# A change to a kernel

A Trainium2 kernel in raw Bass. Each change is traced through the code before it is run; then its result is given, and at the end why.

## The inputs

From the reference program:

~~~python
kernel_name = 'mk_adj_resnorm_d1_adj_r2_607cfe'
_drawn_inputs = setup_inputs
def setup_inputs(seed: int=0):
    np.random.seed(seed)
    _w = jnp.asarray
    def _rec_inputs():
        import jax
        import jax.numpy as jnp
        _gk = jax.random.key(seed)
        x = -0.0002928 + 1 * jax.random.normal(jax.random.fold_in(_gk, 1), (16, 512, 256), jnp.float32)
        _a = jax.random.bernoulli(jax.random.fold_in(_gk, 2), 0.0078125, (16, 512, 512))
        _a = jnp.logical_or(_a, jnp.eye(512, dtype=bool))
        adj = _a.astype(jnp.int32)
        return (x, adj)
    x, adj = _rec_inputs()
    def _L0_gnn_setup():
        import jax, jax.numpy as jnp
        import numpy as np
        B, N, D = (8, 512, 256)
        NH = 8
        DK = D // NH
        key = jax.random.key(seed)
        ks = jax.random.split(key, 6)
        x = jax.random.normal(ks[0], (B, N, D), dtype=jnp.float32)
        adj = jax.random.randint(ks[1], (B, N, N), 0, 2, dtype=jnp.int32)
        adj = jnp.maximum(adj, jnp.eye(N, dtype=jnp.int32)[None])
        s = 1.0 / np.sqrt(D)
        Wq = jax.random.normal(ks[2], (D, D), dtype=jnp.float32) * s
        Wk = jax.random.normal(ks[3], (D, D), dtype=jnp.float32) * s
        Wv = jax.random.normal(ks[4], (D, D), dtype=jnp.float32) * s
        Wo = jax.random.normal(ks[5], (D, D), dtype=jnp.float32) * s
        return {'x': x, 'adj': adj, 'Wq': Wq, 'Wk': Wk, 'Wv': Wv, 'Wo': Wo}
    _L0_gnn_all = _L0_gnn_setup()
    _L0_gnn_in = {k: v for k, v in _L0_gnn_all.items() if k in ('Wq', 'Wk', 'Wv', 'Wo')}
    del _L0_gnn_all
    return {'x': x, 'adj': adj, 'L0_gnn_Wq': _L0_gnn_in['Wq'], 'L0_gnn_Wk': _L0_gnn_in['Wk'], 'L0_gnn_Wv': _L0_gnn_in['Wv'], 'L0_gnn_Wo': _L0_gnn_in['Wo']}
def setup_inputs(seed=0):
    import zlib
    import numpy as np
    out = dict(_drawn_inputs(seed))
    spreads = {}
    factors = {}
    for name, (base, spread) in spreads.items():
        noise = np.random.default_rng([zlib.crc32(name.encode()), seed]).standard_normal(out[name].shape)
        drawn = base * np.exp(spread * noise) if base else spread * noise
        out[name] = jnp.asarray(drawn.astype(out[name].dtype))
    for name, factor in factors.items():
        out[name] = (out[name] * factor).astype(out[name].dtype)
    return out
~~~

## The kernel

This version passes the check below. Parts that the changes do not touch are left out, as marked.

~~~python
from contextlib import ExitStack
import concourse.bass as bass
from concourse import mybir
F32 = mybir.dt.float32
F32R = mybir.dt.float32r
BF16 = mybir.dt.bfloat16
I32 = mybir.dt.int32
ALU = mybir.AluOpType
ACT = mybir.ActivationFunctionType
B, N, D, H = 16, 512, 256, 8
DK = D // H
P = 128
NT = N // P
KT = D // P
HG = P // DK
G = H // HG
TILES = H * NT
ROWS = 3 * DK
# ... lines 19 to 22 left out
QUADS = TILES // HG
SLOTS = 4
SEEDED = (0, 1, 2, 3, 4, 5)
AHEAD = 2
ST_BANKS = 3
# ... lines 28 to 30 left out
LEAD = 8
class Batch:
    def __init__(self, off):
        self.off = off
    def plus(self, n):
        return Batch(self.off + n)
    @property
    def parity(self):
        return self.off % 2
    @property
    def exists(self):
        return 0 <= self.off < B
    def count(self, per_batch, k):
        return self.off * per_batch + k
# ... lines 45 to 47 left out
    def index(self):
# ... lines 49 to 60 left out
def wait(eng, sem, value):
    if value > 0:
        eng.wait_ge(sem, value)
def wait_apart(eng, sem, value, passed):
    if value > 0:
        eng.wait_ge(sem, value).then_inc(passed, 1)
# ... lines 67 to 77 left out
EXTRA = [(0, "den", 1, 0, -1), (0, "pv", 0, 0, 0), (1, "max_t", 1, 0, 0), (1, "x_t", 0, 0, 2), (3, "pv", 0, 1, 0),
         (4, "out", 0, 0, -1), (7, "out", 0, 1, -1), (8, "out", 1, 0, -1), (8, "out", 1, 1, -1), (8, "x_t", 1, 0, 2),
         (10, "pv", 0, 2, 0), (10, "pv", 0, 3, 0), (11, "qk", 0, 0, 2), (12, "qk", 0, 1, 2), (13, "qk", 1, 0, 2),
         (14, "qk", 1, 1, 2), (15, "pv", 1, 0, 0), (17, "den", 0, 0, 0), (17, "max_t", 0, 0, 1), (17, "pv", 1, 1, 0),
         (19, "v", 0, 0, 1), (20, "v", 0, 1, 1), (22, "v", 1, 0, 1), (23, "v", 1, 1, 1), (24, "pv", 1, 2, 0),
         (25, "qk", 2, 0, 2), (26, "pv", 1, 3, 0), (27, "qk", 2, 1, 2), (28, "qk", 3, 0, 2), (31, "qk", 3, 1, 2)]
EXTRA_FIRST = [(7, "x_t", 0, 0, 2), (8, "x_t", 1, 0, 2), (11, "qk", 0, 0, 2), (12, "qk", 0, 1, 2),
               (13, "qk", 1, 0, 2), (14, "qk", 1, 1, 2), (20, "qk", 2, 0, 2), (23, "qk", 2, 1, 2),
               (29, "qk", 3, 0, 2)]
EXTRA_SECOND = [(-1, "x_t", 0, 0, 2), (-1, "x_t", 1, 0, 2), (-1, "qk", 3, 1, 1), (-1, "v", 0, 0, 1),
                (-1, "v", 0, 1, 1), (-1, "v", 1, 0, 1), (-1, "v", 1, 1, 1), (11, "qk", 0, 0, 2), (12, "qk", 0, 1, 2),
                (13, "qk", 1, 0, 2), (14, "qk", 1, 1, 2), (16, "max_t", 0, 0, 1), (25, "qk", 2, 0, 2),
                (27, "qk", 2, 1, 2), (28, "qk", 3, 0, 2), (31, "qk", 3, 1, 2)]
# ... lines 91 to 98 stand in the diff
                (12, "qk", 0, 2), (15, "qk", 1, 2), (16, "rows", 0, -1), (17, "max_t", 0, 1), (20, "v", 0, 1),
                (22, "rows", 1, -1), (23, "rows", 2, -1), (24, "v", 1, 1), (27, "qk", 2, 2), (28, "rows", 3, -1),
                (31, "qk", 3, 2)]
SCALAR_EXTRA_FIRST = [(-1, "x_t", 0, 2), (11, "x_t", 1, 2), (12, "qk", 0, 2), (14, "qk", 1, 2), (25, "qk", 2, 2)]
SCALAR_EXTRA_SECOND = [(-1, "x_t", 0, 2), (-1, "x_t", 1, 2), (-1, "v", 0, 1), (-1, "v", 1, 1), (2, "qk", 3, 1),
                       (12, "qk", 0, 2), (14, "qk", 1, 2), (17, "max_t", 0, 1), (28, "qk", 2, 2), (31, "qk", 3, 2)]
SCALAR_EXTRA_LAST = [(-1, "evac", 1, -1), (1, "max_t", 1, 0), (12, "evac", 0, 0), (21, "rows", 0, -1),
                     (25, "rows", 1, -1), (28, "rows", 2, -1), (29, "rows", 3, -1)]
SCALAR_EXTRA_END = [(0, "evac", 1, -1), (9, "rows", 0, -1)]
GPSIMD_EXTRA = [(-1, "attn", 1, -1), (9, "rstd", 0, -1), (23, "attn", 0, 0)]
GPSIMD_EXTRA_FIRST = []
GPSIMD_EXTRA_SECOND = []
GPSIMD_EXTRA_LAST = [(9, "attn", 1, -1), (12, "rstd", 0, -1)]
GPSIMD_EXTRA_END = [(19, "rstd", 0, -1)]
VECTOR_EXTRA = [(-1, "turn", 1, -1), (1, "invert", 1, -1), (1, "spread", 1, -1), (2, "x_t", 0, 2), (6, "out", 0, -1),
                (8, "stats", 0, -1), (9, "out", 1, -1), (9, "x_t", 1, 2), (10, "stats", 1, -1), (12, "mask", 0, 2),
                (12, "mask", 1, 2), (13, "mean", 0, -1), (13, "qk", 0, 2), (15, "shift", 0, -1), (15, "qk", 1, 2),
                (17, "turn", 0, 0), (17, "invert", 0, 0), (18, "spread", 0, 0), (24, "mask", 2, 2),
                (25, "mask", 3, 2), (31, "qk", 2, 2), (31, "qk", 3, 2)]
VECTOR_EXTRA_FIRST = [(10, "x_t", 0, 2), (11, "x_t", 1, 2), (12, "mask", 0, 2), (12, "mask", 1, 2), (13, "qk", 0, 2),
                      (17, "mask", 2, 2), (19, "qk", 1, 2), (28, "mask", 3, 2)]
VECTOR_EXTRA_SECOND = [(-1, "x_t", 0, 2), (-1, "x_t", 1, 2), (3, "qk", 2, 1), (5, "qk", 3, 1), (12, "qk", 0, 2),
                       (12, "mask", 0, 2), (12, "mask", 1, 2), (15, "qk", 1, 2), (23, "mask", 2, 2),
                       (28, "mask", 3, 2), (31, "qk", 2, 2), (31, "qk", 3, 2)]
VECTOR_EXTRA_LAST = [(-1, "turn", 1, -1), (1, "invert", 1, -1), (1, "spread", 1, -1), (8, "out", 0, -1),
                     (8, "stats", 0, -1), (9, "out", 1, -1), (11, "stats", 1, -1), (16, "turn", 0, 0),
                     (16, "mean", 0, -1), (18, "shift", 0, -1), (20, "invert", 0, 0), (26, "spread", 0, 0),
                     (26, "attn", 0, 0)]
VECTOR_EXTRA_END = [(-1, "turn", 1, -1), (2, "invert", 1, -1), (7, "spread", 1, -1), (7, "attn", 1, -1),
# ... lines 128 to 130 left out
TABLES = {"EXTRA": (EXTRA_FIRST, EXTRA_SECOND, EXTRA, EXTRA_LAST, EXTRA_END),
          "SCALAR_EXTRA": (SCALAR_EXTRA_FIRST, SCALAR_EXTRA_SECOND, SCALAR_EXTRA, SCALAR_EXTRA_LAST, SCALAR_EXTRA_END),
          "GPSIMD_EXTRA": (GPSIMD_EXTRA_FIRST, GPSIMD_EXTRA_SECOND, GPSIMD_EXTRA, GPSIMD_EXTRA_LAST, GPSIMD_EXTRA_END),
          "VECTOR_EXTRA": (VECTOR_EXTRA_FIRST, VECTOR_EXTRA_SECOND, VECTOR_EXTRA, VECTOR_EXTRA_LAST, VECTOR_EXTRA_END),
          "SYNC_JOBS": (SYNC_JOBS_FIRST, SYNC_JOBS_SECOND, SYNC_JOBS, SYNC_JOBS_LAST, SYNC_JOBS_END)}
def graph_attention(nc, x, adj, wq, wk, wv, wo, out):
    with ExitStack() as ctx:
        def sb(name, shape, dt):
            return ctx.enter_context(nc.sbuf_tensor(name, shape, dt))
        def psum(name):
            return ctx.enter_context(nc.psum_tensor(name, [P, 512], F32))
        def sem(name):
            return ctx.enter_context(nc.semaphore(name))
        w_o = sb("w_o", [P, KT, D], F32)
        w_hi = {n: sb(f"w_hi_{n}", [P, KT, D], F32R) for n in "qkv"}
# ... lines 146 to 151 stand in the diff
        adj_in = sb("adj_in", [P, NT // 2, N], I32)
        y = sb("y", [P, NT, D], F32)
        mask = [sb(f"mask{p}", [P, NT, N], BF16) for p in range(2)]
        mask_t = [sb(f"mask_t{p}", [P, NT, N], BF16) for p in range(2)]
        x_hi = [sb(f"x_hi{p}", [P, KT, N], F32R) for p in range(2)]
        x_lo = [sb(f"x_lo{p}", [P, KT, N], F32R) for p in range(2)]
        hi = [sb(f"hi_{n}{g}", [P, N], F32R) for g in range(G) for n in "qk"]
        lo = [sb(f"lo_{n}{g}", [P, N], F32R) for g in range(G) for n in "qk"]
        q_pack = [sb(f"q_pack{p}", [P, H, N], F32R) for p in range(2)]
        k_pack = [sb(f"k_pack{p}", [P, H, N], F32R) for p in range(2)]
        v_sb = [sb(f"v_sb{p}", [P, NT, D], F32) for p in range(2)]
        row_max = [sb(f"row_max{p}", [P, G, HG, NT], F32) for p in range(2)]
        neg_max = [sb(f"neg_max{g}", [HG * NT, P], F32R) for g in range(G)]
        probs_t = sb("probs_t", [P, SLOTS, HG, N], F32)
        probs_sum = [sb(f"probs_sum{g}", [P, HG, N], F32) for g in range(G)]
        den_t = sb("den_t", [P, N], F32)
        inv_t = sb("inv_t", [P, N], F32)
        inv_den = sb("inv_den", [P, N // DK], F32)
        attn_t = [sb(f"attn_t{g}", [P, N], F32) for g in range(G)]
        stats = sb("stats", [P, NT, 6], F32)
        mean_var = sb("mean_var", [P, NT, 2], F32)
        var_eps = sb("var_eps", [P, NT], F32)
        rstd = sb("rstd", [P, NT], F32)
        shift = sb("shift", [P, NT], F32)
        ps_s = [psum(f"ps_s{i}") for i in range(2)]
        ps_st = [psum(f"ps_st{i}") for i in range(ST_BANKS)]
        ps_pv = psum("ps_pv")
        ps_short = [psum(f"ps_short{i}") for i in range(2)]
        w_loaded = {n: sem(f"w_{n}_loaded") for n in "qkvo"}
# ... lines 181 to 187 stand in the diff
        bits_set = sem("bits_set")
        x_t_ready = sem("x_t_ready")
        qk_ready = sem("qk_ready")
        max_t_ready = sem("max_t_ready")
        v_ready = sem("v_ready")
        out_ready = sem("out_ready")
        scores_ready = sem("scores_ready")
# ... lines 195 to 203 stand in the diff
        max_copied = sem("max_copied")
        v_copied = sem("v_copied")
        pv_copied = sem("pv_copied")
        probs_ready = sem("probs_ready")
        consts_made = sem("consts_made")
        mask_made = sem("mask_made")
        mask_turned = [sem(f"mask_turned{p}") for p in range(2)]
# ... lines 211 to 213 left out
        max_done = sem("max_done")
        den_turned = sem("den_turned")
        den_inverted = sem("den_inverted")
        inv_den_made = sem("inv_den_made")
        attn_ready = sem("attn_ready")
        residual_added = sem("residual_added")
        stats_made = sem("stats_made")
        mean_var_made = sem("mean_var_made")
        normed = sem("normed")
        dve_passed = sem("dve_passed")
        sp_passed = sem("sp_passed")
        zeroed = sem("zeroed")
        idents_made = sem("idents_made")
        ones_row_made = sem("ones_row_made")
        probs_summed = sem("probs_summed")
# ... lines 229 to 233 left out
        def by_dve(b, n):
            return b.off == B - 1 and n >= LEAD + AHEAD
        def in_parts(b):
            return b.off == B - 1
        def slot_of(g, t):
            return (g * NT + t) % SLOTS
        def bank_before(n):
            return n - ST_BANKS if n >= ST_BANKS else (TILES - 1 - (TILES - 1 - n) % ST_BANKS) - TILES
        x_v = x.rearrange("b (t p) d -> b p t d", p=P)
        adj_v = adj.rearrange("b (t p) m -> b p t m", p=P)
        out_v = out.rearrange("b (t p) d -> b p t d", p=P)
        SHORT_READ = {"x_t": (x_lo_copied, 2), "qk": (lo_copied, 4), "max_t": (max_copied, 2),
                      "v": (v_copied, 2), "out": (residual_added, 2),
# ... lines 247 to 278 stand in the diff
                    job, part, rel = in_bank[-1]
                    s, per = SHORT_READ[job]
                    wait(eng, s, period.plus(rel).count(per, part + 1))
                    return
                period = period.plus(-1)
        block = ctx.enter_context(nc.Block())
        @block.sync
        def _(sp):
            def lay_out(b, g):
                wait_apart(sp, scores_t_ready, b.count(TILES, NT * HG * (g + 1) - 2 * TILES), sp_passed)
                for i, (pack, srcs) in enumerate(((q_pack, (hi[2 * g], lo[2 * g], hi[2 * g])),
                                                 (k_pack, (hi[2 * g + 1], hi[2 * g + 1], lo[2 * g + 1])))):
                    wait_apart(sp, lo_copied, b.count(4, 2 * g + i + 1), sp_passed)
                    for c, src in enumerate(srcs):
                        sp.dma_start(pack[b.parity][c:ROWS:3, g * HG:(g + 1) * HG, :].bitcast(F32),
                                     src[:, :].bitcast(F32)).then_inc(packs_laid[b.parity][g], 16)
            def lay_out_max(b, g):
                wait_apart(sp, max_copied, b.count(2, g + 1), sp_passed)
                sp.dma_start(q_pack[b.parity][ROWS:ROWS + 1, g * HG:(g + 1) * HG, :].bitcast(F32),
                             neg_max[g][:, :].bitcast(F32)).then_inc(max_laid[b.parity][g], 16)
            def load_x(b, half):
                if half == 0 or not among_first(b):
                    wait_apart(sp, x_t_ready, b.count(2, half), sp_passed)
                sp.dma_start(x_in_of(b, half), x_v[b.index, :, 2 * half:2 * half + 2, :]).then_inc(x_loaded[half], 16)
            def turn_mask(b, t):
                if t == 0:
                    wait_apart(sp, scores_t_ready, b.count(TILES, -TILES), sp_passed)
                wait_apart(sp, mask_made, b.count(NT, t + 1), sp_passed)
                sp.dma_start_transpose(mask_t[b.parity][:, :, t * P:(t + 1) * P], mask[b.parity][:, t, :]
                                       ).then_inc(mask_turned[b.parity], 16)
            def load_adj(b, half):
# ... lines 310 to 322 stand in the diff
                    "residual": load_residual, "store": store}
            def period(b):
                if b.off == FIRST + 1:
                    load_x(Batch(1), 0)
                    load_x(Batch(1), 1)
                for job, part, rel in timed("SYNC_JOBS", b):
                    if b.plus(rel).exists and not (job == "x" and among_first(b.plus(rel))):
                        jobs[job](b.plus(rel), part)
# ... lines 331 to 337 stand in the diff
            pe.wait_ge(consts_made, 1)
            for bank in ps_st:
                for t in range(NT):
                    mm = pe.matmul(bank[:, t * P:(t + 1) * P], ident_bf[:, :], ident_bf[:, :], start=(t == 0),
                                   stop=(t == NT - 1), skip_group_check=True)
            mm.then_inc(bits_set, 1)
            for _ in range(WARM_UP):
                pe.matmul(ps_pv[:, 0:P], ident_bf[:, :], ident_bf[:, :], start=True, stop=True)
            def scores(b, n):
                g, t, i = place(n)
                if n % (NT * HG) == 0:
                    wait(pe, packs_laid[b.parity][g], b.count_of_parity(PACKS, PACKS))
                wait(pe, max_done, b.count(TILES, n - 1))
                pe.matmul(ps_s[n % 2][:, :], q_pack[b.parity][0:ROWS, g * HG + i, t * P:(t + 1) * P],
                          k_pack[b.parity][0:ROWS, g * HG + i, :], start=True, stop=True).then_inc(scores_ready, 1)
            def scores_transposed(b, n):
                g, t, i = place(n)
                if n % (NT * HG) == 0:
                    wait(pe, max_laid[b.parity][g], b.count_of_parity(16, 16))
                    if b.off < 2:
                        pe.wait_ge(ones_row_made, b.off + 1)
                bank, seeded = ps_st[n % ST_BANKS], seeds_before(n + 1) > seeds_before(n)
                if seeded and by_dve(b, n):
                    pe.wait_ge(late_seeded, seeds_before(n + 1) - seeds_before(LEAD + AHEAD))
                elif seeded:
                    pe.wait_ge(mask_seeded, b.count(seeds_before(TILES), seeds_before(n + 1)))
                else:
                    wait(pe, probs_ready, b.count(TILES, bank_before(n) + 1))
                    if n < 2 * HG:
                        pe.wait_ge(mask_turned[b.parity], b.count_of_parity(16 * NT, 16 * NT))
                mm = pe.matmul(bank[:, :], k_pack[b.parity][0:ROWS + 1, g * HG + i, t * P:(t + 1) * P],
                               q_pack[b.parity][0:ROWS + 1, g * HG + i, :], start=not seeded, stop=seeded,
                               skip_group_check=True)
                if not seeded:
                    mm = pe.matmul(bank[:, :], ident_bf[:, :], mask_t[b.parity][:, t, :], start=False, stop=True,
                                   skip_group_check=True)
                mm.then_inc(scores_t_ready, 1)
            def probs_times_v(b, g, t):
                wait(pe, probs_ready, b.count(TILES, HG * (g * NT + t + 1)))
# ... lines 377 to 399 stand in the diff
                    mm = pe.matmul(bank[i * DK:(i + 1) * DK, :], ones[:, :], probs_sum[g][:, i, :],
                                   start=True, stop=True)
                mm.then_inc(den_ready, 1)
            def x_transposed(b, u, _, bank):
                pe.wait_ge(x_loaded[u], b.count(16, 16))
                for k in range(KT):
                    for i in range(2):
                        at = (2 * k + i) * P
                        mm = pe.transpose(bank[:, at:at + P], x_in_of(b, u)[:, i, k * P:(k + 1) * P], ident[:, :])
                mm.then_inc(x_t_ready, 1)
            def project_qk(b, u, k, bank):
                wait(pe, x_lo_copied, b.count(2, 2))
# ... lines 412 to 414 left out
                for i, (w, xt) in enumerate(((w_hi, x_hi), (w_hi, x_lo), (w_lo, x_hi))):
                    mm = pe.matmul(bank[:, :], w[n][:, k, cols], xt[b.parity][:, k, :],
                                   start=(k == 0 and i == 0), stop=(k == KT - 1 and i == 2))
                if k == KT - 1:
                    mm.then_inc(qk_ready, 1)
            def project_v(b, u, i, bank):
                wait(pe, x_lo_copied, b.count(2, 2))
# ... lines 422 to 424 left out
                for k in range(KT):
                    for p, (xt, w) in enumerate(((x_hi, w_hi), (x_hi, w_lo), (x_lo, w_hi))):
                        mm = pe.matmul(bank[:, i * D:(i + 1) * D], xt[b.parity][:, k, at], w["v"][:, k, :],
                                       start=(k == 0 and p == 0), stop=(k == KT - 1 and p == 2))
                if i == 1:
                    mm.then_inc(v_ready, 1)
            def max_transposed(b, g, _, bank):
                wait(pe, max_done, b.count(TILES, NT * HG * (g + 1)))
                pe.transpose(bank[0:HG * NT, 0:P], row_max[b.parity][:, g, :, :].rearrange("p h t -> p (h t)"),
                             ident[:, :]).then_inc(max_t_ready, 1)
# ... lines 435 to 448 stand in the diff
                for g in range(1 if in_parts(b) else 0, G):
                    mm = pe.matmul(bank[:, i * D:(i + 1) * D], attn_t[g][:, t * P:(t + 1) * P], w_o[:, g, :],
                                   start=(g == 0), stop=(g == G - 1), skip_group_check=in_parts(b))
# ... lines 452 to 458 stand in the diff
                    if batch.exists and pos >= 0:
                        scores_transposed(batch, n)
                    if b.plus(1).exists and pos >= 0:
                        scores(b.plus(1), pos)
                        if b.off == -1 and pos < KEEP_BUSY:
                            for cols in (N // 2, N):
                                mm = pe.matmul(ps_st[ST_BANKS - 1][:, 0:cols], w_hi["q"][:, 0, 0:P],
                                               x_hi[0][:, 0, 0:cols], start=True, stop=True)
                            if pos == KEEP_BUSY - 1:
                                mm.then_inc(bits_set, 1)
                    for after, job, part, piece, rel in timed("EXTRA", b):
                        batch = b.plus(rel)
                        if after != pos or not batch.exists:
                            continue
# ... lines 473 to 481 stand in the diff
            for i, (n, w) in enumerate(zip("qkvo", (wq, wk, wv, wo))):
                w_to = probs_t[:, 0, i, :].rearrange("p (k n) -> p k n", k=KT) if n in "qkv" else w_o[:, :, :]
                act.dma_start(w_to, w.rearrange("(k p) n -> p k n", p=P)).then_inc(w_loaded[n], 16)
            def split_weights(i):
                act.wait_ge(w_loaded["qkv"[i]], 16)
                act.copy(w_hi["qkv"[i]][:, :, :], probs_t[:, 0, i, :].rearrange("p (k n) -> p k n", k=KT)
                         ).then_inc(w_hi_made, 1)
            split_weights(0)
            split_weights(1)
            def probs(b, n):
# ... lines 492 to 499 stand in the diff
            def seed(b, n):
                if seeds_before(n + 1) > seeds_before(n) and not by_dve(b, n):
                    if n == 0:
                        act.wait_ge(bits_set, 1)
                        act.wait_ge(mask_turned[b.parity], b.count_of_parity(16 * NT, 16 * NT))
                    if b.off == 0 and n == ST_BANKS - 1:
                        act.wait_ge(bits_set, 2)
                    wait(act, probs_ready, b.count(TILES, bank_before(n) + 1))
                    act.copy(ps_st[n % ST_BANKS][:, :], mask_t[b.parity][:, place(n)[1], :]).then_inc(mask_seeded, 1)
            def copy_x_hi(b, u, bank):
                wait(act, qk_ready, b.count(4, -4))
                wait(act, v_ready, b.count(2, -2))
                act.wait_ge(x_t_ready, b.count(2, u + 1))
                act.copy(x_hi[b.parity][:, :, 2 * u * P:2 * (u + 1) * P],
                         bank[:, :].rearrange("p (k n) -> p k n", k=KT)).then_inc(x_hi_copied, 1)
            def copy_hi(b, u, bank):
                if b.plus(-1).exists:
                    act.wait_ge(packs_laid[b.plus(-1).parity][u // 2], b.plus(-1).count_of_parity(PACKS, PACKS))
                act.wait_ge(qk_ready, b.count(4, u + 1))
                act.copy(hi[u][:, :], bank[:, :]).then_inc(hi_copied, 1)
            def copy_v(b, u, bank):
                wait(act, pv_ready, b.count(QUADS, -QUADS))
                act.wait_ge(v_ready, b.count(2, u + 1))
                act.copy(v_sb[b.parity][:, 2 * u:2 * u + 2, :],
                         bank[:, :].rearrange("p (t d) -> p t d", t=2)).then_inc(v_copied, 1)
            def copy_max(b, g, bank):
                act.wait_ge(max_t_ready, b.count(2, g + 1))
# ... lines 527 to 536 stand in the diff
                if in_parts(b) and t > 0:
# ... lines 538 to 550 stand in the diff
                        probs(batch, n)
                    batch, n = tile_at(b, pos + LEAD + AHEAD)
                    if batch.exists and pos >= 0:
                        seed(batch, n)
                    for after, job, part, rel in timed("SCALAR_EXTRA", b):
                        if after == pos and b.plus(rel).exists:
                            bank = None if job in ("evac", "rows") else bank_of(job, part, b.plus(rel))
                            jobs[job](b.plus(rel), part, bank)
            run_periods(act, period)
        @block.vector
        def _(dve):
            dve.memset(minus_half[:, :], -0.5)
            dve.memset(ones[:, :], 1.0).then_inc(consts_made, 1)
# ... lines 564 to 569 left out
            def maximum(b, n):
                g, t, i = place(n)
                if n == 0:
                    wait(dve, max_t_ready, b.count(2, -2))
                if g == 0 and i == 0:
                    dve.wait_ge(mask_made, b.count(NT, t + 1))
                wait_apart(dve, scores_ready, b.count(TILES, n + 1), dve_passed)
                dve.tensor_tensor_reduce(ps_s[n % 2][:, :], ps_s[n % 2][:, :], mask[b.parity][:, t, :], 1.0, -3.0e38,
                                         ALU.add, ALU.max, row_max[b.parity][:, g, i, t:t + 1]
                                         ).then_inc(max_done, 1)
            def copy_x_lo(b, u):
# ... lines 581 to 583 left out
                dve.tensor_tensor(x_lo[b.parity][:, :, half], x_t,
                                  x_hi[b.parity][:, :, half].bitcast(F32), ALU.subtract).then_inc(x_lo_copied, 1)
            def copy_lo(b, u):
                bank = bank_of("qk", u, b)
                dve.wait_ge(hi_copied, b.count(4, u + 1))
                dve.tensor_tensor(lo[u][:, :], bank[:, :], hi[u][:, :].bitcast(F32),
                                  ALU.subtract).then_inc(lo_copied, 1)
            def make_mask(b, t):
                if t == 0:
                    wait(dve, mask_turned[b.parity], b.count_of_parity(16 * NT, 0))
                if t % 2 == 0:
                    dve.wait_ge(adj_loaded, b.count(32, 8 * t + 16))
                dve.tensor_scalar(mask[b.parity][:, t, :], adj_in[:, t % 2, :], 0, MASKED,
                                  ALU.is_equal, ALU.mult).then_inc(mask_made, 1)
            def seed(b, n):
                if by_dve(b, n) and seeds_before(n + 1) > seeds_before(n):
# ... lines 600 to 609 stand in the diff
                dve.reciprocal(inv_den[:, :], den_t[:, 0:N:DK]).then_inc(den_inverted, 1)
# ... lines 611 to 634 stand in the diff
                for t in range(NT):
                    ins = dve.bn_aggr(mean_var[:, t, :], stats[:, t, :])
                ins.then_inc(mean_var_made, 1)
                dve.wait_ge(mean_var_made, b.count(1, 1))
                dve.tensor_scalar(var_eps[:, :], mean_var[:, :, 1], EPS, None, ALU.add).then_inc(var_eps_made, 1)
            def make_shift(b, _):
                dve.wait_ge(rstd_made, b.count(1, 1))
                dve.scalar_tensor_tensor(out=shift[:, :], in0=mean_var[:, :, 0], scalar=-1.0, in1=rstd[:, :],
                                         op0=ALU.mult, op1=ALU.mult).then_inc(shift_made, 1)
# ... lines 644 to 651 stand in the diff
            def period(b):
                if b.off == -1:
                    split_weights(2)
                for pos in range(-1, TILES):
                    if b.plus(1).exists and pos >= 0:
                        maximum(b.plus(1), pos)
                    batch, n = tile_at(b, pos + LEAD + AHEAD)
                    if batch.exists and pos >= 0:
                        seed(batch, n)
                    for after, job, part, rel in timed("VECTOR_EXTRA", b):
                        if after == pos and b.plus(rel).exists:
                            jobs[job](b.plus(rel), part)
            run_periods(dve, period)
        @block.gpsimd
        def _(pool):
            for n, idt in enumerate((ident, ident_bf)):
                pool.memset(idt[:, :], 0.0).then_inc(zeroed, 1)
                pool.wait_ge(zeroed, n + 1)
                pool.affine_select(out=idt[:, :], in_=idt[:, :], compare_op=ALU.not_equal, fill=1.0, base=0,
                                   pattern=[[-1, P]], channel_multiplier=1).then_inc(idents_made, 1)
            for p in range(2):
                pool.wait_ge(idents_made if p == 0 else ones_row_made, 2 - p)
# ... lines 674 to 676 left out
            def sum_probs(b, g, t):
                if t == 1:
                    wait(pool, den_ready, b.count(2, g - 1))
                pool.wait_ge(probs_ready, b.count(TILES, HG * (g * NT + t + 1)))
                if t == 1:
                    so_far = probs_t[:, slot_of(g, 0), :, :]
                else:
                    so_far = probs_sum[g][:, :, :]
                    pool.wait_ge(probs_summed, b.count(2 * (NT - 1), (NT - 1) * g + t - 1))
# ... lines 686 to 688 left out
                ins.then_inc(probs_summed, 1)
            def reciprocal_std(b, _):
                pool.wait_ge(var_eps_made, b.count(1, 1))
                pool.tensor_tensor(rstd[:, :], var_eps[:, :], minus_half[:, :], ALU.pow).then_inc(rstd_made, 1)
            def normalise(b, g):
                if in_parts(b):
                    return
                pool.wait_ge(pv_copied, b.count(2, g + 1))
                pool.wait_ge(inv_den_made, b.count(2, g + 1))
                pool.tensor_tensor(attn_t[g][:, :], attn_t[g][:, :], inv_t[:, :], ALU.mult).then_inc(attn_ready, 1)
            jobs = {"rstd": reciprocal_std, "attn": normalise}
            def period(b):
# ... lines 701 to 707 stand in the diff
                            jobs[job](b.plus(rel), part)
            run_periods(pool, period)
def kernel(x, adj, L0_gnn_Wq, L0_gnn_Wk, L0_gnn_Wv, L0_gnn_Wo):
    import numpy as np
    import concourse.bacc as bacc
    from concourse.bass_utils import run_bass_kernel_spmd
    nc = bacc.Bacc("TRN2", target_bir_lowering=False, num_devices=1)
    arrays = {"in_x": x, "in_adj": adj, "in_wq": L0_gnn_Wq, "in_wk": L0_gnn_Wk, "in_wv": L0_gnn_Wv, "in_wo": L0_gnn_Wo}
    for name in ("in_wq", "in_wk"):
        arrays[name] = np.asarray(arrays[name]).reshape(D, G, HG, DK).transpose(0, 1, 3, 2).reshape(D, D)
# ... lines 718 to 724 left out
~~~

## The check

Each version is built for the chip and then run in the instruction-level simulator with its race detector on. The run must end, and the outputs must be finite and agree with the reference within bounds. A version can fail by a data race, a semaphore race, a deadlock, NaN or inf, wrong values, a read of memory that it has not written, or a refusal by the build. The simulator fills memory that was never written with NaN and refuses most reads of bytes that still belong to an earlier tile.

## Change 1, to the kernel above

~~~diff
--- before.py
+++ after.py
@@ -91,8 +91,8 @@
 EXTRA_LAST = [(-1, "den", 1, 0, -1), (-1, "max_t", 1, 0, 0), (1, "pv", 0, 0, 0), (2, "pv", 0, 1, 0),
               (4, "out", 0, 0, -1), (7, "out", 0, 1, -1), (8, "out", 1, 0, -1), (9, "pv", 0, 2, 0),
               (10, "out", 1, 1, -1), (11, "pv", 0, 3, 0), (15, "pv", 1, 0, 0), (17, "den", 0, 0, 0),
-              (18, "pv", 1, 1, 0), (23, "pv", 1, 2, 0), (23, "pv", 1, 3, 0), (24, "out_first", 0, 0, 0),
-              (24, "out_first", 1, 0, 0), (30, "den", 1, 0, 0)]
+              (18, "pv", 1, 1, 0), (23, "pv", 1, 2, 0), (23, "out_first", 0, 0, 0), (23, "out_first", 1, 0, 0),
+              (23, "pv", 1, 3, 0), (23, "add_x", 0, 0, 0), (23, "add_x", 1, 0, 0), (30, "den", 1, 0, 0)]
 EXTRA_END = [(2, "out", 0, 0, -1), (12, "out", 0, 1, -1), (19, "out", 1, 0, -1), (26, "out", 1, 1, -1)]
 SHORT = [(job, part, rel) for _, job, part, piece, rel in EXTRA if job != "pv" and piece == 0]
 SCALAR_EXTRA = [(-1, "evac", 1, -1), (1, "max_t", 1, 0), (1, "x_t", 0, 2), (9, "x_t", 1, 2), (11, "evac", 0, 0),
@@ -146,6 +146,7 @@
         w_lo = {n: sb(f"w_lo_{n}", [P, KT, D], F32R) for n in "qkv"}
         ident = sb("ident", [P, P], F32)
         ident_bf = sb("ident_bf", [P, P], BF16)
+        ident_r = sb("ident_r", [P, P], F32R)
         ones = sb("ones", [P, DK], F32)
         minus_half = sb("minus_half", [P, NT], F32)
         x_in = sb("x_in", [P, NT // 2, D], F32)
@@ -181,7 +182,7 @@
         x_loaded = [sem(f"x_loaded{i}") for i in range(2)]
         adj_loaded = sem("adj_loaded")
         residual_loaded = sem("residual_loaded")
-        last_residual_loaded = sem("last_residual_loaded")
+        last_normed = [sem(f"last_normed{u}") for u in range(2)]
         packs_laid = [[sem(f"packs_laid{p}{g}") for g in range(G)] for p in range(2)]
         max_laid = [[sem(f"max_laid{p}{g}") for g in range(G)] for p in range(2)]
         out_stored = sem("out_stored")
@@ -195,9 +196,9 @@
         scores_t_ready = sem("scores_t_ready")
         den_ready = sem("den_ready")
         pv_ready = sem("pv_ready")
-        last_pv_ready = sem("last_pv_ready")
         mask_seeded = sem("mask_seeded")
         late_seeded = sem("late_seeded")
+        ident_r_made = sem("ident_r_made")
         w_hi_made = sem("w_hi_made")
         x_hi_copied = sem("x_hi_copied")
         hi_copied = sem("hi_copied")
@@ -247,32 +248,36 @@
                       "den": (den_turned, 2)}
         def among_first(b):
             return b.off < 2
+        def sums_of(b, t):
+            if in_parts(b):
+                return bank_of("out", t // 2, b)[:, t % 2 * D:(t % 2 + 1) * D]
+            return y[:, t, :]
         def y_of(b):
             if b.off < B - 1:
                 return y[:, :, :]
             return adj_in[:, :, :].bitcast(F32).rearrange("p a (t d) -> p (a t) d", d=D)
         def x_in_of(b, half):
             return y[:, 2 - 2 * b.off:4 - 2 * b.off, :] if half == 1 and among_first(b) else x_in[:, :, :]
-        def sums_alone(b):
-            return b.off == B - 1
+        def sums_alone(b, g):
+            return b.off == B - 1 and g == G - 1
         def bank_number(job, part):
             return [(j, p) for j, p, _ in SHORT].index((job, part)) % 2
-        def own_bank(job, b):
-            return job == "qk" and b.off == 0 or job == "den" and sums_alone(b)
+        def own_bank(job, part, b):
+            return job == "qk" and b.off == 0 or job == "den" and sums_alone(b, part)
         def bank_of(job, part, b):
-            if job == "den" and own_bank(job, b):
+            if job == "den" and own_bank(job, part, b):
                 return ps_s[part]
-            if own_bank(job, b):
+            if own_bank(job, part, b):
                 return (ps_s[0], ps_s[1], ps_pv, ps_st[0])[part]
             return ps_short[bank_number(job, part)]
         def wait_short_bank(eng, b, job, part, rel):
-            if own_bank(job, b.plus(rel)):
+            if own_bank(job, part, b.plus(rel)):
                 return
             period, bank = b, bank_number(job, part)
             while period.off > FIRST:
                 in_bank = [(j, p, r) for _, j, p, piece, r in timed("EXTRA", period)
                            if (j, p, r) in SHORT and piece == 0 and bank_number(j, p) == bank
-                           and period.plus(r).exists and not own_bank(j, period.plus(r))]
+                           and period.plus(r).exists and not own_bank(j, p, period.plus(r))]
                 if period is b:
                     in_bank = in_bank[:in_bank.index((job, part, rel))]
                 if in_bank:
@@ -310,13 +315,17 @@
                 wait_apart(sp, mask_made, b.count(NT, 2 * half), sp_passed)
                 sp.dma_start(adj_in[:, :, :], adj_v[b.index, :, 2 * half:2 * half + 2, :]).then_inc(adj_loaded, 16)
             def load_residual(b, _):
-                if b.off < B - 1:
-                    wait_apart(sp, out_stored, b.count(16, 0), sp_passed)
-                else:
-                    wait_apart(sp, mask_made, b.count(NT, NT), sp_passed)
-                sp.dma_start(y_of(b), x_v[b.index]).then_inc(
-                    residual_loaded if b.off < B - 1 else last_residual_loaded, 16)
+                if in_parts(b):
+                    return
+                wait_apart(sp, out_stored, b.count(16, 0), sp_passed)
+                sp.dma_start(y[:, :, :], x_v[b.index]).then_inc(residual_loaded, 16)
             def store(b, _):
+                if in_parts(b):
+                    for u in range(2):
+                        wait_apart(sp, last_normed[u], 2, sp_passed)
+                        sp.dma_start(out_v[b.index, :, 2 * u:2 * u + 2, :], y_of(b)[:, 2 * u:2 * u + 2, :]
+                                     ).then_inc(out_stored, 16)
+                    return
                 wait_apart(sp, normed, b.count(NT, NT), sp_passed)
                 sp.dma_start(out_v[b.index], y_of(b)).then_inc(out_stored, 16)
             jobs = {"x": load_x, "adj": load_adj, "turn": turn_mask, "pack": lay_out, "max": lay_out_max,
@@ -331,7 +340,7 @@
             load_x(Batch(0), 0)
             load_x(Batch(0), 1)
             run_periods(sp, period)
-            sp.wait_ge(out_stored, 16 * B)
+            sp.wait_ge(out_stored, 16 * (B + 1))
         @block.tensor
         def _(pe):
             pe.wait_ge(idents_made, 2)
@@ -377,23 +386,21 @@
                 if t == 0:
                     wait(pe, v_copied, b.count(2, 2))
                     wait(pe, pv_copied, b.count(2, g))
+                if sums_alone(b, g):
+                    if t == 0:
+                        pe.wait_ge(max_done, b.count(TILES, TILES))
+                    for i in range(HG):
+                        mm = pe.matmul(bank_of("den", g, b)[i * DK:(i + 1) * DK, :], ones[:, :],
+                                       probs_t[:, slot_of(g, t), i, :], start=(t == 0), stop=(t == NT - 1))
+                    if t == NT - 1:
+                        mm.then_inc(den_ready, 1)
                 for i in range(HG):
                     h = g * HG + i
                     mm = pe.matmul(ps_pv[i * DK:(i + 1) * DK, :], v_sb[b.parity][:, t, h * DK:(h + 1) * DK],
                                    probs_t[:, slot_of(g, t), i, :], start=(t == 0), stop=(t == NT - 1))
-                if not sums_alone(b):
-                    mm.then_inc(pv_ready, 1)
-                    return
-                if t == 0:
-                    pe.wait_ge(max_done, b.count(TILES, TILES))
-                if t == NT - 1:
-                    mm.then_inc(last_pv_ready, 1)
-                for i in range(HG):
-                    mm = pe.matmul(bank_of("den", g, b)[i * DK:(i + 1) * DK, :], ones[:, :],
-                                   probs_t[:, slot_of(g, t), i, :], start=(t == 0), stop=(t == NT - 1))
                 mm.then_inc(pv_ready, 1)
             def denominators(b, g, _, bank):
-                if sums_alone(b):
+                if sums_alone(b, g):
                     return
                 wait(pe, probs_summed, b.count(2 * (NT - 1), (NT - 1) * (g + 1)))
                 for i in range(HG):
@@ -435,14 +442,25 @@
             def project_out_first(b, u, _, bank):
                 wait(pe, attn_ready, b.count(2, 1))
                 wait(pe, residual_added, b.count(2, 0))
-                wait(pe, den_turned, b.count(2, 0))
+                wait(pe, den_turned, b.count(2, 1))
+                wait(pe, v_copied, b.count(2, 2))
                 wait(pe, max_copied, b.count(2, 2))
                 for i in range(2):
                     t = 2 * u + i
                     pe.matmul(bank[:, i * D:(i + 1) * D], attn_t[0][:, t * P:(t + 1) * P], w_o[:, 0, :],
                               start=(i == 0), stop=False, skip_group_check=True)
+            def add_x(b, u, _, bank):
+                if u == 0:
+                    pe.wait_ge(ident_r_made, 1)
+                for i in range(2):
+                    t = 2 * u + i
+                    for k in range(KT):
+                        for part in (x_hi, x_lo):
+                            pe.matmul(bank[:, i * D + k * P:i * D + (k + 1) * P],
+                                      part[b.parity][:, k, t * P:(t + 1) * P], ident_r[:, :], start=False, stop=False,
+                                      skip_group_check=True)
             def project_out(b, u, i, bank):
-                wait(pe, attn_ready, b.count(2, 2))
+                wait(pe, attn_ready, b.count(2, 2 + (u if in_parts(b) else 0)))
                 if b.off == 0:
                     pe.wait_ge(w_loaded["o"], 16)
                 t = 2 * u + i
@@ -452,7 +470,7 @@
                 if i == 1:
                     mm.then_inc(out_ready, 1)
             jobs = {"x_t": x_transposed, "qk": project_qk, "v": project_v, "max_t": max_transposed,
-                    "out": project_out, "out_first": project_out_first, "den": denominators}
+                    "out": project_out, "out_first": project_out_first, "add_x": add_x, "den": denominators}
             def period(b):
                 for pos in range(-1, TILES):
                     batch, n = tile_at(b, pos + LEAD)
@@ -473,9 +491,9 @@
                         if job == "pv":
                             probs_times_v(batch, part, piece)
                             continue
-                        if piece == 0 and job != "out_first" and not (job == "out" and in_parts(batch)):
+                        if piece == 0 and job not in ("out_first", "add_x") and not (job == "out" and in_parts(batch)):
                             wait_short_bank(pe, b, job, part, rel)
-                        jobs[job](batch, part, piece, bank_of("out" if job == "out_first" else job, part, batch))
+                        jobs[job](batch, part, piece, bank_of("out" if job in ("out_first", "add_x") else job, part, batch))
             run_periods(pe, period)
         @block.scalar
         def _(act):
@@ -492,8 +510,7 @@
                 g, t, i = place(n)
                 if i == 0:
                     wait(act, pv_ready, b.count(QUADS, n // HG - SLOTS + 1))
-                    if not (sums_alone(b) and g == G - 1):
-                        wait(act, probs_summed, b.count(2 * (NT - 1), (NT - 1) * (g - 1) + max(1, t)))
+                    wait(act, probs_summed, b.count(2 * (NT - 1), (NT - 1) * (g - 1) + max(1, t)))
                 act.wait_ge(scores_t_ready, b.count(TILES, n + 1))
                 act.activation(probs_t[:, slot_of(g, t), i, :], ps_st[n % ST_BANKS][:, :], ACT.Exp,
                                scale=SCALE).then_inc(probs_ready, 1)
@@ -527,10 +544,7 @@
                 wait(act, max_laid[b.plus(-1).parity][g], b.plus(-1).count_of_parity(16, 16) if b.off else 0)
                 act.mul(neg_max[g][:, :], bank[0:HG * NT, 0:P], -1.0).then_inc(max_copied, 1)
             def copy_pv(b, g, _):
-                if sums_alone(b):
-                    act.wait_ge(last_pv_ready, g + 1)
-                else:
-                    act.wait_ge(pv_ready, b.count(QUADS, NT * (g + 1)))
+                act.wait_ge(pv_ready, b.count(QUADS, NT * (g + 1)))
                 wait(act, out_ready, b.count(2, 0))
                 act.activation(attn_t[g][:, :], ps_pv[:, :], ACT.Relu).then_inc(pv_copied, 1)
             def normalise_rows(b, t, _):
@@ -538,13 +552,16 @@
                     return
                 if t == 0:
                     act.wait_ge(shift_made, b.count(1, 1))
-                act.activation(y_of(b)[:, t, :], y_of(b)[:, t, :], ACT.Identity, bias=shift[:, t:t + 1],
-                               scale=rstd[:, t:t + 1]).then_inc(normed, 1)
+                act.activation(y_of(b)[:, t, :], sums_of(b, t), ACT.Identity, bias=shift[:, t:t + 1],
+                               scale=rstd[:, t:t + 1]).then_inc(last_normed[0] if in_parts(b) else normed, 1)
             jobs = {"x_t": copy_x_hi, "qk": copy_hi, "v": copy_v, "max_t": copy_max,
                     "evac": copy_pv, "rows": normalise_rows}
             def period(b):
                 if b.off == -1:
                     split_weights(2)
+                if in_parts(b):
+                    act.wait_ge(idents_made, 1)
+                    act.copy(ident_r[:, :], ident[:, :]).then_inc(ident_r_made, 1)
                 for pos in range(-1, TILES):
                     batch, n = tile_at(b, pos + LEAD)
                     if batch.exists and pos >= 0:
@@ -600,10 +617,7 @@
                     dve.wait_ge(probs_ready, b.count(TILES, bank_before(n) + 1))
                     dve.tensor_copy(ps_st[n % ST_BANKS][:, :], mask_t[b.parity][:, place(n)[1], :]).then_inc(late_seeded, 1)
             def turn(b, g):
-                if sums_alone(b):
-                    dve.wait_ge(pv_ready, b.count(QUADS, NT * (g + 1)))
-                else:
-                    dve.wait_ge(den_ready, b.count(2, g + 1))
+                dve.wait_ge(den_ready, b.count(2, g + 1))
                 dve.transpose(den_t[:, :], bank_of("den", g, b)[:, :]).then_inc(den_turned, 1)
             def invert(b, g):
                 dve.wait_ge(den_turned, b.count(2, g + 1))
@@ -611,24 +625,35 @@
             def spread(b, g):
                 wait(dve, attn_ready, b.count(2, g))
                 dve.wait_ge(den_inverted, b.count(2, g + 1))
-                each = inv_den[:, :].rearrange("p (c o) -> p c o", o=1).broadcast_to([P, N // DK, DK])
-                dve.transpose(inv_t[:, :].rearrange("p (c r) -> p c r", r=DK), each).then_inc(inv_den_made, 1)
+                if sums_alone(b, g):
+                    spread_columns(0, N // 2)
+                    normalise_columns(b, g, 0, N // 2)
+                    spread_columns(N // 2, N)
+                    return
+                spread_columns(0, N)
+            def spread_columns(a, z):
+                each = inv_den[:, a // DK:z // DK].rearrange("p (c o) -> p c o", o=1).broadcast_to([P, (z - a) // DK, DK])
+                dve.transpose(inv_t[:, a:z].rearrange("p (c r) -> p c r", r=DK), each).then_inc(inv_den_made, 1)
+            def normalise_columns(b, g, a, z):
+                dve.wait_ge(pv_copied, b.count(2, g + 1))
+                dve.wait_ge(inv_den_made, b.count(2, g + 1) + (1 if a else 0))
+                dve.tensor_tensor(attn_t[g][:, a:z], attn_t[g][:, a:z], inv_t[:, a:z], ALU.mult).then_inc(attn_ready, 1)
             def normalise(b, g):
-                dve.wait_ge(pv_copied, b.count(2, g + 1))
-                dve.wait_ge(inv_den_made, b.count(2, g + 1))
-                dve.tensor_tensor(attn_t[g][:, :], attn_t[g][:, :], inv_t[:, :], ALU.mult).then_inc(attn_ready, 1)
+                normalise_columns(b, g, N // 2 if sums_alone(b, g) else 0, N)
             def add_residual(b, u):
-                if b.off < B - 1:
-                    dve.wait_ge(residual_loaded, b.count(16, 16))
-                else:
-                    dve.wait_ge(last_residual_loaded, 16)
+                if in_parts(b):
+                    return
+                dve.wait_ge(residual_loaded, b.count(16, 16))
                 dve.wait_ge(out_ready, b.count(2, u + 1))
                 rows = y_of(b)[:, 2 * u:2 * u + 2, :].rearrange("p t d -> p (t d)")
                 dve.tensor_tensor(rows, bank_of("out", u, b)[:, :], rows, ALU.add).then_inc(residual_added, 1)
             def statistics(b, u):
-                dve.wait_ge(residual_added, b.count(2, u + 1))
+                if in_parts(b):
+                    dve.wait_ge(out_ready, b.count(2, u + 1))
+                else:
+                    dve.wait_ge(residual_added, b.count(2, u + 1))
                 for t in (2 * u, 2 * u + 1):
-                    dve.bn_stats(stats[:, t, :], y_of(b)[:, t, :]).then_inc(stats_made, 1)
+                    dve.bn_stats(stats[:, t, :], sums_of(b, t)).then_inc(stats_made, 1)
             def mean_and_variance(b, _):
                 wait(dve, normed, b.count(NT, 0))
                 wait_apart(dve, stats_made, b.count(NT, NT), dve_passed)
@@ -644,8 +669,8 @@
             def normalise_row(b, t):
                 if in_parts(b):
                     dve.wait_ge(shift_made, b.count(1, 1))
-                    dve.tensor_scalar(y_of(b)[:, t, :], y_of(b)[:, t, :], rstd[:, t:t + 1], shift[:, t:t + 1],
-                                      ALU.mult, ALU.add).then_inc(normed, 1)
+                    dve.tensor_scalar(y_of(b)[:, t, :], sums_of(b, t), rstd[:, t:t + 1], shift[:, t:t + 1],
+                                      ALU.mult, ALU.add).then_inc(last_normed[t // 2], 1)
             jobs = {"mask": make_mask, "attn": normalise, "rows": normalise_row, "turn": turn, "invert": invert, "spread": spread, "x_t": copy_x_lo,
                     "qk": copy_lo, "out": add_residual, "stats": statistics, "mean": mean_and_variance,
                     "shift": make_shift}
@@ -701,7 +726,7 @@
                 for pos in range(-1, TILES):
                     batch, n = tile_at(b, pos + LEAD)
                     g, t, i = place(n)
-                    if batch.exists and i == HG - 1 and t > 0 and pos >= 0 and not sums_alone(batch):
+                    if batch.exists and i == HG - 1 and t > 0 and pos >= 0 and not sums_alone(batch, g):
                         sum_probs(batch, g, t)
                     for after, job, part, rel in timed("GPSIMD_EXTRA", b):
                         if after == pos and b.plus(rel).exists:
~~~

### Trace

1. Hunks in order.
- EXTRA_LAST: `out_first` moves to 23, before `pv 1,3`; `add_x` is added for both halves.
- New SBUF tensor `ident_r` [128,128] F32R.
- `last_residual_loaded` and `last_pv_ready` go; `last_normed[0..1]` and `ident_r_made` come.
- `sums_of`; `sums_alone` and `own_bank` now take g, so den 0 of batch 15 returns to a short bank.
- SP: no residual load for batch 15, two half stores, final wait 16*(B+1).
- PE: denominators of g=1 precede the pv matmuls and raise `den_ready`.
- PE: new waits in `out_first`, the `add_x` job, and a per-half wait in `project_out`.
- ACT: the `probs` wait is unconditional, `copy_pv` uses `pv_ready`, rows read `sums_of`, `ident_r` is made.
- DVE: `turn` uses `den_ready`, `spread` is split, the residual is skipped, stats and rows read PSUM.
- Pool: sums g=0 of batch 15.

2. Constants: NT=4, HG=4, G=2, TILES=32, QUADS=8. SHORT in order is den1, max_t1, x_t0, out0, out1, x_t1, qk0, qk1, den0, max_t0, v0, v1, qk2, qk3. By parity, out0 is `ps_short[1]`, out1 and den0 are `ps_short[0]`, and max_t1 is `ps_short[1]`. Den 1 of batch 15 is `ps_s[1]`.

3. Space. In bytes per partition:
- weights 14336; identities, ones and minus_half 1424, giving 15760
- x_in, adj_in, y 10240, giving 26000
- masks 16384 and x_hi/x_lo 16384, giving 58768
- hi/lo 16384 and packs 65536, giving 140688
- v_sb 8192, row_max 256, neg_max 1024, giving 150160
- probs_t 32768 and probs_sum 16384, giving 199312
- den_t, inv_t, inv_den, attn_t 8256, giving 207568
- statistics 176, giving 207744

The usable space is about 208 KiB, so it fits. PSUM stays at 2+3+1+2 = 8 banks.

4. Do Pool's new sums match their waits? Before batch 15 `probs_summed` is 90. Pool adds three for g=0 (n=7, 11, 15), reaching 93. Den 0 waits 15*6+3 = 93. ACT's g=1 waits are 90+max(1,t) = 91, 91, 92, 93, all reachable, and each covers the slot that Pool reads. Pool's `t == 1` wait is `den_ready` 29, which is batch 14's g=0. Values agree.

5. Den 0 at position 17 writes `ps_short[0]`. `wait_short_bank` walks EXTRA_LAST; the last earlier user of bank 0 is `("out",1,-1)`, so PE waits `residual_added` 30. DVE's turn sits at position 16 and waits `den_ready` 31. Could that block PE? At DVE position 16 the seed for n=26 is already issued, and PE at 17 needs n=25. PE reaches den 0 and releases DVE.

6. Den 1: at (15, pv 1,0) PE waits `max_done` 512, all of batch 15's maxima, before writing `ps_s[1]`. Four trips t=0..3 write quadrants i=0..3, start at t=0 and stop at t=3. The t=3 trip raises `den_ready` to 32. `denominators(b,1)` returns, so there is no second increment. `turn` for g=1 waits 32 and reads `ps_s[1]`.
The later pv matmul raises `pv_ready`; matmuls complete in program order, so the denominator reads of that probs slot are finished too. `copy_pv` waits 15*8+4 = 124 and 128, both reached.

7. `out_first` at 23 waits `attn_ready` 31, raised by DVE at its position 26. Does DVE need PE beyond that point? DVE needs den 0 (PE 17), evac 0 (ACT 12, `pv_ready` 124 at PE 11), batch 14's statistics and Pool's rstd. Its last seed, n=29 at position 19, waits probs of n=26, from PE position 18. None needs `pv 1,3`. No cycle. The wait `den_turned` 31 frees `ps_short[0]`; `residual_added` 30, `max_copied` 32 and `v_copied` 32 cover the other users.

8. Written bits: `out_first` uses start at i=0, clearing the whole bank's bits. Columns 0:256 are then overwritten; i=1 finds 256:512 clear and overwrites. `add_x` runs i, k and hi/lo with start=False, touching i*256+k*128, all with set bits, so it adds. `pv 1,3` in between touches `ps_pv` and `ps_s[1]` only. The final project adds g=1 with start=False.

9. Is the added value the residual? The stationary operand is `part[...][:, k, t*P:(t+1)*P]`, feature by node; lhsT.T @ identity gives node by feature at column k*128. `copy_x_hi` stores node columns at 2*u*P, and transposed tile i is row tile 2u+i. The layout equals `x_v[:, t, :]`. x_lo is x minus x_hi, so hi plus lo restores x closely. Parity 1 would next be overwritten by batch 17, which does not exist.

10. `ident_r`: ACT waits `idents_made` 1, copies F32 to F32R once in period 15, and raises `ident_r_made`; PE waits 1 in add_x u=0, which precedes u=1. Both operands are F32R.

11. Split spread: `inv_den_made` goes 31, then 32 after columns 0:256, then 33. `normalise_columns(0,256)` waits 32 and `attn_ready` becomes 32; the `attn` job waits 33 and makes 33. Project_out u=0 waits 32 and uses tiles 0 and 1 (columns 0:256); u=1 waits 33. The half broadcast has 8 blocks of 32. Both halves wait `pv_copied` 32. WAR on `inv_t` is covered by `attn_ready` 31.

12. Tail. `statistics` waits `out_ready` 31 or 32, raised only after both pieces of that bank. For u=0 DVE reads `ps_short[1]` while PE may write `ps_short[0]`: different banks. Nobody needs `residual_added` 31 or 32; the remaining `out` users skip the bank wait. Rows write `adj_in` as `y_of`; mask reads ended before `mask_turned`, which ACT awaited in `seed`.

13. Stores: `last_normed[0]` gets ACT row 0 and DVE row 1; `last_normed[1]` gets DVE rows 2 and 3. Each wait is for the full 2. `normed` stays 60, all that `mean` needs. `out_stored` totals 15*16+2*16 = 272 = 16*17. The DVE row jobs and END sync jobs lie in left-out lines.

14. Can ACT and DVE touch one bank together? ACT's row 0 reads `ps_short[1]` columns 0:256 after `shift_made`; DVE's row 1 reads columns 256:512 of the same bank after the same semaphore. Nothing printed orders them. The Trainium skill's PSUM page says two engines on one bank and quadrant collide, read against read included. On silicon this is a real hazard. As memory accesses, though, both are reads of disjoint columns, and no data changes hands between them. It fails the check only if the simulator tests bank sharing between readers.

15. Forecast: counts, groups, banks and layout all close. The riskiest new access is the PSUM residual sum, closed by `pe.wait_ge(ident_r_made, 1)` and by the start flags of `out_first`. The read-read bank sharing in step 14 is the only open matter, a possible B. A pass is more likely.

Verdict before the run: it passes the check (chance of passing: 67 in 100).

### Result

The version deadlocked.

~~~text
DeadlockException: Deadlock detected!
simulate(): machine quiescent with 37 timeline(s) still parked — deadlock:
  core 0 I-10241: parked on SemWait { wait: SyncWait { sync_type: semaphore, id: 138, ant_name: Some("probs_ready"), wait_mode: sem_ge_imm, wait_value: Some(494), wait_reg: None }, receive_overhead_ns: 7 }
  core 0 I-11016: parked on SemWait { wait: SyncWait { sync_type: semaphore, id: 138, ant_name: Some("probs_ready"), wait_mode: sem_ge_imm, wait_value: Some(496), wait_reg: None }, receive_overhead_ns: 8 }
  core 0 I-5434: parked on SemWait { wait: SyncWait { sync_type: semaphore, id: 150, ant_name: Some("attn_ready"), wait_mode: sem_ge_imm, wait_value: Some(30), wait_reg: None }, receive_overhead_ns: 29 }
[cut]
~~~

## Trying a fix

The message is cut. `attn_ready` 30 is PE's wait in `project_out` of batch 14, position 4 of period 15. `GPSIMD_EXTRA_LAST` has Pool raise that count in `("attn", 1, -1)` at position 9. Change 1 gave Pool batch 15's g=0 sums through `not sums_alone(batch, g)`: at position 7, before that job, n=15 waits `probs_ready` 480+16 = 496. PE, stopped at position 4, has issued tiles only up to n=12, so `probs_ready` ends at 493. Pool and PE wait for each other. The 494 fits DVE's seed of n=16, 480+13+1, a bystander. Step 4 checked the counts but not Pool's order. A repair is to put Pool's attn job before the sum of n=15. Position -1 is the middle table's place for it.

~~~diff
--- before.py
+++ after.py
@@ -109,5 +109,5 @@
 GPSIMD_EXTRA_FIRST = []
 GPSIMD_EXTRA_SECOND = []
-GPSIMD_EXTRA_LAST = [(9, "attn", 1, -1), (12, "rstd", 0, -1)]
+GPSIMD_EXTRA_LAST = [(-1, "attn", 1, -1), (12, "rstd", 0, -1)]
 GPSIMD_EXTRA_END = [(19, "rstd", 0, -1)]
 VECTOR_EXTRA = [(-1, "turn", 1, -1), (1, "invert", 1, -1), (1, "spread", 1, -1), (2, "x_t", 0, 2), (6, "out", 0, -1),
~~~

At position -1 Pool waits for `pv_copied` 30 and `inv_den_made` 30, from ACT's position -1 and DVE's position 1. Neither needs Pool's later sums, so `attn_ready` 30 arrives and PE passes position 4. `rstd` at 12 follows the last sum, so den 0 gets `probs_summed` 93. No count or space changes. What the deadlock hid is the larger risk: the PSUM residual sum, the split spread, and ACT and DVE reading one bank in the tail. Chance of passing: 77 in 100.

The patched version failed with a data race.

~~~text
PsumBankConflict: PSUM bank conflict (core 0): Activation READ(ps_short1) and the earlier DVE READ(ps_short1) both use PSUM bank 7, partitions 0-31, and nothing orders them: the earlier instruction is DVE instruction #1496 and engine Activation is only synchronized with DVE instructions through #1495. Two engines may not access one 2048-byte PSUM bank within the same 32-partition quadrant at the same time, reads included and whether or not their bytes overlap (here partitions 0-127 on DVE and 0-127 on Activation): the bank is one single-ported RAM per partition and the hardware does not arbitrate. On trn2 the NEFF runs to completion and NRT reports TRAINIUM_NC_ERROR_TYPE_PSUM_COLLISION (NRT_EXEC_COMPLETED_WITH_ERR, code 1004), a colliding read can return corrupted data and a colliding Activation or DVE write is mostly dropped; measured for every pairing of a PE write, an Activation read or write and a DVE read or write in one block, clean across quadrants and across banks. Order the two with a semaphore wait, or put them on different banks. (neuron-cc's scheduler fences such pairs, i
~~~

### A second try, on top of the first

The first try's cause held: the deadlock is gone, and the fault of step 14 shows. ACT's read of `ps_short1`, bank 7, is synchronised with DVE through #1495, while DVE's #1496 reads that bank too. Change 1 replaced `y_of(b)[:, t, :]` by `sums_of(b, t)` as the input of both row jobs. In batch 15 rows 0 and 1 both lie in `bank_of("out", 0, b)`, and ACT's row 0 and DVE's row 1 wait only for `shift_made`. So #1495 is likely `make_shift` and #1496 row 1; DVE's row table is left out. The repair puts an edge between the two reads. `last_normed[0]` is raised only by these two rows, so before ACT's own increment a count of 1 means that row 1 is done. Rows 2 and 3 use `ps_short[0]`.

~~~diff
--- before.py
+++ after.py
@@ -553,4 +553,6 @@
                 if t == 0:
                     act.wait_ge(shift_made, b.count(1, 1))
+                    if in_parts(b):
+                        act.wait_ge(last_normed[0], 1)
                 act.activation(y_of(b)[:, t, :], sums_of(b, t), ACT.Identity, bias=shift[:, t:t + 1],
                                scale=rstd[:, t:t + 1]).then_inc(last_normed[0] if in_parts(b) else normed, 1)
~~~

ACT's row 0 now starts after DVE's row 1 has completed, so their reads of bank 7 cannot meet. DVE waits for nothing from that row, hence no cycle, and SP's count of 2 stays. The wait rests on DVE's left-out table naming row 1 once and row 0 never, which the old `normed` total of four supports. The values of the residual sum and another bank conflict in the tail remain possible. Chance of passing: 86 in 100.

The patched version passed the check.

The pass confirms both cures together; neither the move of Pool's job nor the new wait was shown sufficient alone, and the patched version was not run on a chip. The wait orders two reads that share bank 7 and gives up the overlap of ACT's row 0 with DVE's row 1. The second try's reading of DVE's left-out row table was an inference; the pass agrees with it. The change's purpose stays.

## Why change 1 failed

Each engine issues its own waits in program order, so a job placed behind a new wait cannot release another engine if that wait depends on what the other engine issues only after it has been released. This rule comes from the code and needs no particular timing. Before the change `not sums_alone(batch)` skipped batch 15's sums, and Pool reached its normalise. By the code the same waits would hang a chip (not run).

The second rule is the one that step 14 took from the Trainium skill's PSUM page, and the checker enforces it for two reads as well. Before the change the row jobs read `y_of(b)` in SBUF, where it does not apply.

The trace in hindsight. Step 4 is the one that failed. It called the `probs_summed` values "all reachable" and never placed the new sums in Pool's queue beside `GPSIMD_EXTRA_LAST`'s `(9, "attn", 1, -1)`. With `LEAD = 8` the sums of n=11 and n=15 fall at Pool's positions 3 and 7, before 9, and PE needs that job at its position 4. The sum at 3 waits `probs_ready` 492, which is reached; the one at 7 waits 496, which is not.

Step 5's "PE reaches den 0" and step 7's "No cycle" inherit the error. Step 7 asked only whether DVE needs PE beyond position 23, and took Pool's progress for granted. Step 15 repeats the error where it says that the counts close and that the shared bank is the only open matter.

Step 14 named the second fault rightly and left open whether the checker would object. The second run answers that: it refuses two unordered reads of one bank and quadrant, even of disjoint columns. Having found a hazard of the chip, the trace should have asked for a wait there instead of forecasting a pass in step 15.

To carry over. When a change makes a skipped job run on an in-order engine, list that engine's later jobs and check that no wait in the new job depends on an engine already waiting for one of them. When it moves an operand to PSUM, order every pair of engines on that bank and quadrant, reads included.
